# A change to a kernel

A Trainium2 kernel in raw Bass. Each change is traced through the code before it is run; then its result is given, and at the end why.

## The inputs

From the reference program:

~~~python
kernel_name = 'mk_adaln_d1_jaxref_r4_f00bca'
_drawn_inputs = setup_inputs
def setup_inputs(seed: int=0):
    np.random.seed(seed)
    _w = jnp.asarray
    def _L0_attn_setup():
        import jax, jax.numpy as jnp
        import numpy as np
        EPS = 1e-08
        def _combine(c1, c2):
            a1, b1 = c1
            a2, b2 = c2
            return (a1 * a2, a2 * b1 + b2)
        key = jax.random.key(seed)
        ks = jax.random.split(key, 5)
        B, S, D = (4, 512, 256)
        H = 2 * D
        x = jax.random.normal(ks[0], (B, S, D), dtype=jnp.float32)
        rms_scale = jnp.ones((D,), dtype=jnp.float32)
        split_scale = jax.random.uniform(ks[1], (D,), dtype=jnp.float32)
        W_K = jax.random.normal(ks[2], (D, H), dtype=jnp.float32) * D ** (-0.5)
        W_ugg = jax.random.normal(ks[3], (D, 3 * H), dtype=jnp.float32) * D ** (-0.5)
        W_out = jax.random.normal(ks[4], (H, D), dtype=jnp.float32) * H ** (-0.5)
        return {'x': x, 'rms_scale': rms_scale, 'split_scale': split_scale, 'W_K': W_K, 'W_ugg': W_ugg, 'W_out': W_out}
    _L0_attn_in = _L0_attn_setup()
    def _L0_ffn_setup():
        import jax, jax.numpy as jnp
        import numpy as np
        N_EMBED = 256
        FFN_HIDDEN = 1024
        NUM_EXPERTS = 8
        TOP_K = 2
        key = jax.random.key(seed)
        ks = jax.random.split(key, 8)
        d, f, E = (N_EMBED, FFN_HIDDEN, NUM_EXPERTS)
        s_d = 1.0 / np.sqrt(d)
        s_f = 1.0 / np.sqrt(f)
        return {'x': jax.random.normal(ks[0], (2, 512, d), dtype=jnp.float32), 'Wg': jax.random.uniform(ks[1], (d, E), jnp.float32, -s_d, s_d), 'bg': jax.random.uniform(ks[2], (E,), jnp.float32, -s_d, s_d), 'W1': jax.random.uniform(ks[3], (E, d, f), jnp.float32, -s_d, s_d), 'b1': jax.random.uniform(ks[4], (E, f), jnp.float32, -s_d, s_d), 'W2': jax.random.uniform(ks[5], (E, f, d), jnp.float32, -s_f, s_f), 'b2': jax.random.uniform(ks[6], (E, d), jnp.float32, -s_f, s_f)}
    _L0_ffn_in = _L0_ffn_setup()
    _L0_c = _w((lambda *s: np.random.randn(*s).astype(np.float32) * 0.05)(4, 256))
    _L0_wmod = _w((lambda *s: np.random.randn(*s).astype(np.float32) * 0.05)(256, 6 * 256) * 256 ** (-0.5))
    _d = {'L0_attn_x': _L0_attn_in['x'], 'L0_attn_rms_scale': _L0_attn_in['rms_scale'], 'L0_attn_split_scale': _L0_attn_in['split_scale'], 'L0_attn_W_K': _L0_attn_in['W_K'], 'L0_attn_W_ugg': _L0_attn_in['W_ugg'], 'L0_attn_W_out': _L0_attn_in['W_out'], 'L0_ffn_Wg': _L0_ffn_in['Wg'], 'L0_ffn_bg': _L0_ffn_in['bg'], 'L0_ffn_W1': _L0_ffn_in['W1'], 'L0_ffn_b1': _L0_ffn_in['b1'], 'L0_ffn_W2': _L0_ffn_in['W2'], 'L0_ffn_b2': _L0_ffn_in['b2'], 'L0_c': _L0_c, 'L0_wmod': _L0_wmod}
    _x0 = _d['L0_attn_x']
    _d['L0_attn_x'] = jax.random.normal(jax.random.fold_in(jax.random.key(seed), 1), (4, 1024, 256), dtype=_x0.dtype)
    del _x0
    return _d
def setup_inputs(seed=0):
    import zlib
    import numpy as np
    out = dict(_drawn_inputs(seed))
    spreads = {'L0_attn_rms_scale': (1.0, 0.6)}
    factors = {'L0_attn_split_scale': 4.433,
     'L0_attn_W_K': 8.0,
     'L0_ffn_bg': 8.0,
     'L0_ffn_b1': 25.42,
     'L0_ffn_b2': 8.0}
    for name, (base, spread) in spreads.items():
        noise = np.random.default_rng([zlib.crc32(name.encode()), seed]).standard_normal(out[name].shape)
        drawn = base * np.exp(spread * noise) if base else spread * noise
        out[name] = jnp.asarray(drawn.astype(out[name].dtype))
    for name, factor in factors.items():
        out[name] = (out[name] * factor).astype(out[name].dtype)
    return out
~~~

## The kernel

This version passes the check below. Parts that the changes do not touch are left out, as marked.

~~~python
from contextlib import ExitStack
import concourse.bass as bass
from concourse import mybir
F32 = mybir.dt.float32
F32R = mybir.dt.float32r
BF16 = mybir.dt.bfloat16
I32 = mybir.dt.int32
ALU = mybir.AluOpType
ACT = mybir.ActivationFunctionType
AX = mybir.AxisListType.X
D = 256
H = 512
E = 8
FF = 1024
NF = FF // 128
T = 512
TE = 256
MW = 8
DW = D + MW
NG = 8
NB = 4
TOK = NG * T
CAP = TOK
MAGIC = 0x5F3759DF
KINDS = (("in_gated", 2), ("u_gated", 1), ("k_ready", 0), ("out_gated", 3))
X_LOADED = ("x_loaded0", "x_loaded1", "x_loaded2")
SEMAPHORES = (
    "x_loaded0", "x_loaded1", "x_loaded2", "wk_loaded", "wugg_loaded", "wout_loaded", "wmod_loaded", "wmod2_loaded",
    "vec_loaded", "gate_loaded", "b2_loaded", "const_made", "iota_made", "vec_turned", "vec_copied", "c_sigmoid",
    "c_silu", "scale_made", "mod_made", "mod0_copied", "mod_copied", "mod_guarded", "mod_written", "mod_loaded0",
    "mod_loaded1", "mod_loaded2", "zero_made", "pads_zeroed", "w_high", "w_low", "wout_high", "wout_low", "b1_copied",
    "x_stats", "x_scaled", "h_ready", "h_squared", "rms_ready", "xn_ready", "xn_turned", "xn_high", "xn_low",
    "h_gated", "main_done", "in_gated", "k_ready", "out_gated", "u_gated", "w_ready", "scanned",
    "o_gated", "o_high", "o_low", "o_low_last", "projected", "y_added", "x2_ready", "x2_stored0", "x2_stored1",
    "x2_stats", "x2_scaled", "x2_scaled_last", "h2_ready", "h2_ready_last", "h2_turned", "h2t_copied", "logits_done",
    "chosen", "ranked", "ranks_read", "places_ready", "sent0", "sent1", "sent2", "counted", "late_ready",
# ... lines 37 to 44 stand in the diff
    out_rows = out.rearrange("b s d -> (b s) d")
    Xd = nc.dram_tensor("disp_x", (E * CAP + E * 256, DW), F32, kind="Internal").ap()
    Xm = Xd.rearrange("r (q c) -> (r q) c", c=MW)
    modd = nc.dram_tensor("mod_rows", (NB, 6 * D), F32, kind="Internal").ap()
    def rows(t, g):
        return t[g * T:(g + 1) * T, :].rearrange("(j p) d -> p j d", p=128)
    with ExitStack() as ctx:
        def sb(stack, name, shape, dt=F32):
            return stack.enter_context(nc.sbuf_tensor(name, shape, dt))
        h2all = sb(ctx, "h2all", [128, 4 * NG, DW])
        wraw0 = sb(ctx, "wraw", [128, 4096])
        mb = sb(ctx, "mb", [128, 3, 6 * D])
        x2b = sb(ctx, "x2b", [128, 2, 4, D])
        ident = sb(ctx, "ident", [128, 128])
        upper = sb(ctx, "upper", [128, 128], BF16)
        ones = sb(ctx, "ones", [128, 128], BF16)
        zcol = sb(ctx, "zcol", [128, 1])
        vrow = sb(ctx, "vrow", [76, 128])
        vT = sb(ctx, "vT", [128, 76])
        sv = sb(ctx, "sv", [128, 2])
        sgc = sb(ctx, "sgc", [128, 8])
        scT = sb(ctx, "scT", [128, 2, NB])
        wg = sb(ctx, "wg", [128, 2, E])
        bgb = sb(ctx, "bgb", [128, E])
        ioi = sb(ctx, "ioi", [128, 210], I32)
# ... lines 70 to 85 left out
        pos = sb(ctx, "pos", [128, 2, 4 * NG], I32)
# ... lines 87 to 91 left out
        prei = sb(ctx, "prei", [128, 2, E], I32)
        nf = sb(ctx, "nf", [128, 2, E])
        few = sb(ctx, "few", [128, 1], I32)
        gl = sb(ctx, "gl", [128, 1])
        lateint = sb(ctx, "lateint", [1, 1], I32)
        ncmp = sb(ctx, "ncmp", [128, 2, E, 14])
        kf2 = sb(ctx, "kf2", [128, 2, E])
        kpk = sb(ctx, "kpk", [128, 2], I32)
        kf = sb(ctx, "kf", [128, E])
        nmint = sb(ctx, "nmint", [128, E], I32)
        tp = [ctx.enter_context(nc.psum_tensor(f"tp{i}", [128, 512], F32)) for i in range(2)]
        mm = [ctx.enter_context(nc.psum_tensor(f"mm{i}", [128, 512], F32)) for i in range(4)]
        yb = [ctx.enter_context(nc.psum_tensor(f"yb{i}", [128, 512], F32)) for i in range(2)]
# ... lines 105 to 119 left out
            cy = sb(p1, "cy", [128, 4])
            og = sb(p1, "og", [128, 2, T])
            oh = sb(p1, "oh", [128, 3, T], F32R)
            ol = sb(p1, "ol", [128, 3, T], F32R)
            h2T = sb(p1, "h2T", [128, 2, T])
        with ExitStack() as p2:
            SH = [None, None]
            SL = [None, None]
            for i in range(2):
                SH[i] = sb(p2, f"SH{i}", [128, 4096], F32R)
                SL[i] = sb(p2, f"SL{i}", [128, 4096], F32R)
            xin = sb(p2, "xin", [128, 2, DW])
            xm = sb(p2, "xm", [128, 2, MW])
            tokb = sb(p2, "tokb", [128, 2], I32)
            wsl = sb(p2, "wsl", [128, 3, 2, 2])
            wB = sb(p2, "wB", [128, 2])
            nom = sb(p2, "nom", [128, 2])
            gbr = sb(p2, "gbr", [128, 2, D])
            fh = sb(p2, "fh", [128, 2, TE], F32R)
            fl = sb(p2, "fl", [128, 2, TE], F32R)
            h32 = sb(p2, "h32", [128, 2, TE])
# ... lines 141 to 146 stand in the diff
        modr = x2f[0:NB, 0:6 * D]
        mtmp = x2f[0:NB, 6 * D:8 * D].rearrange("p (a d) -> p a d", a=2)
        h2f = h2all[:, :, :].rearrange("p a d -> p (a d)")
        wmod_sb = h2f[:, 0:12 * D].rearrange("p (c n) -> p c n", c=2)
        wo_raw = h2f[:, 12 * D:16 * D].rearrange("p (c n) -> p c n", c=4)
        zfill = h2all[:, 31, :]
        wraw = [wraw0[:, :], h2f[:, 0:4096]]
        wat = wraw[0].rearrange("p (c n) -> p c n", c=2)
        em8 = iof[:, 0:32].rearrange("p (j e) -> p j e", j=4)
        ebase = iof[:, 32:64].rearrange("p (j e) -> p j e", j=4)
        thr = iof[:, 64:176].rearrange("p (e m) -> p e m", e=E)
        tq = iof[:, 176:178]
        nom0 = iof[:, 178:180]
        p32 = iof[:, 196:204].rearrange("p (h i) -> p h i", h=2)
        dump = iof[:, 180:196].rearrange("p (j e) -> p j e", j=2)
        S = {name: ctx.enter_context(nc.semaphore("s_" + name)) for name in SEMAPHORES}
        own = {"dve_a": 0, "dve_b": 0, "dve_c": 0, "act_own": 0, "pool_own": 0}
        def past(e, name, n):
            if n > 0:
                e.wait_ge(S[name], n)
        def bc(ap, j):
            return ap.unsqueeze(1).to_broadcast([128, j, ap.shape[-1]])
# ... lines 169 to 184 left out
        def mod(b, n):
            return mb[:, b % 3, n * D:(n + 1) * D]
# ... lines 187 to 230 left out
        def counter(e, engine, names):
            rl = {k: e.alloc_register(f"{engine}_{k}") for k in names}
            for r in rl.values():
                e.reg_mov(r, 0)
            def due(name, by):
                e.reg_add(rl[name], rl[name], by)
                e.wait_ge(S[name], rl[name])
                if engine in ("pool", "sp"):
                    e.sem_inc(S["tick_" + engine], 1)
            return rl, due
        def pads_put(e, n):
            for j in range(2):
                e.indirect_dma_start(out=Xm, out_offset=bass.IndirectOffsetOnAxis(ap=prei[:, j, n:n + 1], axis=0),
                                     in_=prem[:, j, :], in_offset=None).then_inc(S["pads_sent1" if n else "pads_sent0"], 16)
        def sp_program(e):
# ... lines 246 to 258 left out
            e.dma_start(wmod_sb[:, :, 0:512], wmod[:, 0:512].rearrange("(c p) n -> p c n", p=128))\
                .then_inc(S["wmod_loaded"], 16)
            e.dma_start(wat[:, :, 0:H], W_K.rearrange("(c p) n -> p c n", p=128)).then_inc(S["wk_loaded"], 16)
            e.dma_start(wmod_sb[:, :, 512:1536], wmod[:, 512:1536].rearrange("(c p) n -> p c n", p=128))\
                .then_inc(S["wmod2_loaded"], 16)
            e.dma_start(wat[:, :, H:4 * H], W_ugg.rearrange("(c p) n -> p c n", p=128)).then_inc(S["wugg_loaded"], 16)
            e.dma_start(wo_raw, W_out.rearrange("(c p) n -> p c n", p=128)).then_inc(S["wout_loaded"], 16)
            e.dma_start(wg[:, :, :], Wg.rearrange("(c p) n -> p c n", p=128)).then_inc(S["gate_loaded"], 16)
            e.dma_start(bgb[:, :], bg.partition_broadcast(128)).then_inc(S["gate_loaded"], 16)
            e.dma_start(xb[:, 1, :, :], rows(x_rows, 1)).then_inc(S["x_loaded1"], 16)
            e.dma_start(xb[:, 2, :, :], rows(x_rows, 2)).then_inc(S["x_loaded2"], 16)
            e.wait_ge(S["mod_guarded"], 1)
            e.dma_start(modd, modr).then_inc(S["mod_written"], 16)
            e.wait_ge(S["mod_written"], 16)
            e.dma_start(mb[:, 0, 2 * D:6 * D], modd[0, 2 * D:6 * D].partition_broadcast(128))\
                .then_inc(S["mod_loaded0"], 16)
            for b in range(1, 3):
                e.dma_start(mb[:, b, :], modd[b, :].partition_broadcast(128)).then_inc(S[f"mod_loaded{b}"], 16)
            e.wait_ge(S["zero_made"], 1)
            for n in range(E):
                e.dma_start(Xd[n * CAP:n * CAP + 128, :], zfill).then_inc(S["pads_zeroed"], 16)
            e.wait_ge(S["w_low"], 4)
# ... lines 281 to 293 stand in the diff
            e.wait_ge(S["x2_scaled"], NG - 1)
            e.wait_ge(S["x2_scaled_last"], 1)
            e.wait_ge(S["x2_stored0"], 16 * (NG // 2))
            e.wait_ge(S["x2_stored1"], 16 * (NG // 2))
            e.dma_start(b2b[:, :, :].rearrange("p e d -> p (e d)"),
                        b2.rearrange("e d -> (e d)").partition_broadcast(128)).then_inc(S["b2_loaded"], 16)
            r_pos, r_at, r_last = (e.alloc_register("sp_" + k) for k in ("pos", "at", "last"))
            rl, due = counter(e, "sp", ("rows_turned", "meta_copied"))
            def load(rows_of):
                due("rows_turned", 2)
                due("meta_copied", 1)
                for j in range(2):
                    e.dma_start(xin[:, j, :], rows_of(j)).then_inc(S["rows_loaded"], 16)
            r_late = e.alloc_register("sp_late")
            e.wait_ge(S["late_ready"], 1)
            e.reg_load(r_late, lateint[0:1, 0:1])
            e.reg_mov(r_last, CAP - 128)
            e.wait_ge(S["sent0"], 16 * 8 * 4)
            e.wait_ge(S["sent1"], 16 * 8 * 2)
            e.wait_ge(S["pads_sent0"], 32)
            with e.If_ne(r_late, 0):
                e.wait_ge(S["sent2"], 16 * 8 * 2)
                e.wait_ge(S["counts_ready"], 1)
                e.reg_load(r_last, nmint[0:1, 0:1])
            e.sem_inc(S["rows_turned"], 2)
            e.sem_inc(S["meta_copied"], 1)
            for n in range(E):
# ... lines 321 to 324 left out
                e.reg_mov(r_pos, 0)
                def rows_of(j):
                    e.reg_alu(r_at, r_pos, r_last, ALU.min)
                    e.reg_add(r_at, r_at, n * CAP)
                    e.reg_add(r_pos, r_pos, 128)
                    return Xd[bass.ds(e.snap(r_at, min_val=0, max_val=E * CAP - 128), 128), :]
                def tile(first, parts):
                    load(rows_of)
                    if first and n == 0:
                        e.wait_ge(S["counts_ready"], 2)
                        e.reg_load(r_last, nmint[0:1, n:n + 1])
                    if first and n + 2 < E:
# ... lines 337 to 348 left out
        def pool_program(e):
# ... lines 350 to 375 left out
            e.iota(prem[:, :, 4].bitcast(I32), [[128, 2]], base=0, channel_multiplier=1).then_inc(S["meta_made"], 1)
            e.iota(prem[:, :, 5].bitcast(I32), [[0, 2]], base=5, channel_multiplier=0).then_inc(S["meta_made"], 1)
            e.wait_ge(S["vec_copied"], 1)
            e.tensor_tensor(sv[:, :], vT[:, 64:66], vT[:, 66:68], ALU.mult).then_inc(S["scale_made"], 1)
            e.wait_ge(S["c_sigmoid"], 1)
            e.tensor_tensor(scT[:, :, :].rearrange("p c b -> p b c"), vT[:, 68:76].rearrange("p (b c) -> p b c", b=NB),
                            sgc[:, :].rearrange("p (b c) -> p b c", b=NB), ALU.mult).then_inc(S["c_silu"], 1)
            e.wait_ge(S["iota_made"], 6 + E // 2)
            e.tensor_copy(iof[:, 0:196], ioi[:, 0:196]).then_inc(S["iota_made"], 1)
            def token_columns():
# ... lines 386 to 389 left out
                e.iota(h2all[:, :, D + 4].bitcast(I32), [[128, 4 * NG]], base=0, channel_multiplier=1)\
                    .then_inc(S["meta_made"], 1)
                e.iota(h2all[:, :, D + 5].rearrange("p (b t) -> p b t", b=NB).bitcast(I32), [[6, NB], [0, 8]], base=5,
                       channel_multiplier=0).then_inc(S["meta_made"], 1)
            def ln1_modulate(g):
# ... lines 395 to 401 left out
                link(e, e.tensor_tensor(hg, hg, bc(mod(b, 1), 4), ALU.mult), "pool_own")
                e.tensor_tensor(hg, hg, bc(mod(b, 0), 4), ALU.add).then_inc(S["h_ready"], 1)
# ... lines 404 to 407 left out
            def gate_y(g):
# ... lines 409 to 411 left out
                e.tensor_tensor(x2b[:, g % 2, :, :], x2b[:, g % 2, :, :], bc(mod(b, 2), 4), ALU.mult)\
                    .then_inc(S["h_gated"], 1)
            def ln2_modulate(g):
# ... lines 415 to 417 left out
                link(e, e.tensor_tensor(hv, hv, bc(mod(b, 4), 4), ALU.mult), "pool_own")
                e.tensor_tensor(hv, hv, bc(mod(b, 3), 4), ALU.add).then_inc(S["h2_ready"], 1)
            def send(g, half):
# ... lines 421 to 425 left out
                for j in range(4 * g + 2 * half, 4 * g + 2 * half + 2):
                    for p in (pos[:, 0, :], pos[:, 1, :]):
                        e.indirect_dma_start(out=Xd, out_offset=bass.IndirectOffsetOnAxis(ap=p[:, j:j + 1], axis=0),
                                             in_=h2all[:, j, :], in_offset=None).then_inc(S[name], 16)
# ... lines 430 to 440 left out
                low_of_o(4 * g)
                if 2 <= g < NG - 1:
                    ln2_modulate(g - 2)
                if g == 3:
                    e.wait_ge(S["pad_places"], 1)
                    e.wait_ge(S["pads_zeroed"], 16 * E)
                    pads_put(e, 0)
                if g >= 1:
                    gate_y(g - 1)
                low_of_o(4 * g + 1)
                if g >= 3:
                    send(g - 3, 0)
                low_of_o(4 * g + 2)
            g = NG - 1
            send(g - 3, 1)
            ln2_modulate(g - 1)
            send(g - 2, 0)
            send(g - 2, 1)
            for q in range(5, 8):
                split_low(e, 0, q)
            send(g - 1, 0)
# ... lines 462 to 468 stand in the diff
                due("meta_copied", 1)
                for j in range(2):
                    e.indirect_dma_start(out=gbr[:, j, :], out_offset=None, in_=modd.rearrange("b (n d) -> (b n) d", d=D),
                                         in_offset=bass.IndirectOffsetOnAxis(ap=xm[:, j, 5:6].bitcast(I32), axis=0))\
# ... lines 473 to 481 stand in the diff
            gather()
            e.wait_ge(S["pad_places"], 2)
            e.wait_ge(S["few_ready"], 1)
            r_few = e.alloc_register("pool_few")
            e.reg_load(r_few, few[0:1, 0:1])
            with e.If_ne(r_few, 0):
                for n in range(1, E):
                    pads_put(e, n)
                e.wait_ge(S["pads_sent1"], 32 * (E - 1))
            e.sem_inc(S["pads_done"], 1)
            for n in range(E):
                def tile(first, parts):
                    if first and n + 1 < E:
# ... lines 495 to 509 stand in the diff
                e.wait_ge(S[("wk_loaded", "wugg_loaded")[part]], 16)
                e.wait_ge(S["scale_made"], 1)
                e.activation(WH[:, k, cols], wat[:, k, cols], ACT.Copy, scale=sv[:, k:k + 1]).then_inc(S["w_high"], 1)
            def mod_rows(n):
                e.wait_ge(S["mod_made"], n + 3)
                e.activation(modr[:, n * 512:(n + 1) * 512], mm[n][0:NB, :], ACT.Copy).then_inc(S["mod_copied"], 1)
            def ln1_scale(g):
                e.wait_ge(S["x_stats"], g + 1)
                past(e, "y_added", g - 2)
                for j in range(4):
                    i = e.activation(hb[:, g % 3, j, :], xb[:, g % 3, j, :], ACT.Identity,
                                     scale=rsn[:, g % 2, 0, j:j + 1], bias=rsn[:, g % 2, 1, j:j + 1])
                i.then_inc(S["x_scaled"], 1)
            def ln1_square(g):
                e.wait_ge(S["h_ready"], g + 1)
                past(e, "xn_turned", 2 * g)
                past(e, "rms_ready", g - 1)
                for j in range(4):
                    i = e.activation(xnb[:, j, :], hb[:, g % 3, j, :], ACT.Square, accum_out=ss[:, g % 2, j:j + 1])
                i.then_inc(S["h_squared"], 1)
            def ln1_xn(g):
# ... lines 531 to 539 left out
            def gates(g, hc):
# ... lines 541 to 546 left out
                link(e, e.activation(kb[:, hc, 0:1], kb[:, hc, T:T + 1] if g % 2 else zcol[:, :], ACT.Copy), "act_own")
# ... lines 548 to 636 left out
            rl, due = counter(e, "act", ("layer1_done", "hidden_low", "layer2_done", "rows_turned"))
            def part():
                for k in range(2):
                    due("rows_turned", 1)
                    e.activation(fh[:, k, :], tp[k][:, 0:TE], ACT.Copy).then_inc(S["rows_high"], 1)
            e.reg_mov(rl["rows_turned"], 2)
            e.sem_inc(S["gelu_done"], 4)
# ... lines 644 to 648 left out
            for n in range(E):
                def tile(first, parts):
                    c_ = slice(0, 128 * parts)
                    for f in range(NF):
                        due("layer1_done", 1)
                        due("hidden_low", 1)
                        due("layer2_done", 1)
                        bias = b1T[:, n * NF + f:n * NF + f + 1]
                        e.activation(h32[:, f % 2, c_], mm[f % 4][:, c_], ACT.Gelu_apprx_tanh, bias=bias)
                        e.activation(hh[:, f, c_], mm[f % 4][:, c_], ACT.Gelu_apprx_tanh, bias=bias)\
                            .then_inc(S["gelu_done"], 1)
                        if first and n + 1 < E and f >= 4:
# ... lines 661 to 663 left out
        def pe_program(e):
# ... lines 665 to 692 left out
            def project(g, hc):
# ... lines 694 to 700 left out
                for j in range(4):
                    o = yb[j // 2][:, (j % 2) * D:(j % 2 + 1) * D]
# ... lines 703 to 707 left out
            def turn_h2(g):
                e.wait_ge(S["h2_ready"], min(g + 1, NG - 1))
# ... lines 710 to 729 left out
            def rank(g):
# ... lines 731 to 742 left out
                e.matmul(o, ones[:, :], bc(csum[:, :], 4), start=False, stop=True,
# ... lines 744 to 749 left out
            for to, c0 in ((mm[3], D), (yb[0], 0)):
# ... lines 751 to 775 left out
                    rank(g - 3)
                if last:
                    turn_h2(g - 2)
                main(g, 2)
                project(g, 0)
                if last:
                    logits(g - 2)
                main_part(g, 3, 0)
                if not last:
                    turn_xn(g + 1)
                main_part(g, 3, 1)
                project(g, 1)
            g = NG - 1
            rank(g - 2)
            project(g, 2)
            project(g, 3)
            turn_h2(g - 1)
            logits(g - 1)
            turn_h2(g)
            rank(g - 1)
            logits(g)
# ... lines 797 to 803 stand in the diff
                    for j in range(2):
                        i = e.transpose(tp[k][:, j * 128:(j + 1) * 128], xin[:, j, k * 128:(k + 1) * 128], ident[:, :])
                    i.then_inc(S["rows_turned"], 1)
            e.reg_mov(rl["hidden_low"], 2)
            e.sem_inc(S["layer2_done"], NF)
            turn()
            ks = []
            for n in range(E):
                s = n % 2
                w1h, w1l = (t[s][:, 0:2048].rearrange("p (c n) -> p c n", c=2) for t in (SH, SL))
                w2h, w2l = (t[s][:, 2048:4096].rearrange("p (c n) -> p c n", c=NF) for t in (SH, SL))
                split_done(e, n)
                def layer1(f, parts):
                    due("gelu_done", 1)
                    for k in range(2):
                        for t, (a, b) in enumerate(((w1h, fh), (w1h, fl), (w1l, fh))):
                            i = e.matmul(mm[f % 4][:, 0:TE], a[:, k, f * 128:(f + 1) * 128], b[:, k, :],
                                         start=(k == 0 and t == 0), stop=(k == 1 and t == 2))
# ... lines 822 to 828 stand in the diff
                            i = e.matmul(yb[0][:, j * D:(j + 1) * D], a[:, f, j * 128:(j + 1) * 128], b[:, f, :],
                                         start=(f == 0 and j == 0 and t == 0), stop=(f == NF - 1 and t == 2),
                                         skip_group_check=True)
                    i.then_inc(S["layer2_done"], 1)
                def tile(first, parts):
                    due("rows_low", 2)
                    for f in range(NF):
                        layer1(f, parts)
                        if f >= 4:
                            layer2(f - 4, parts)
                    layer2(NF - 4, parts)
                    if first and n == 0:
                        e.wait_ge(S["counts_ready"], 2)
                        ks.extend(counts_of(e))
                    turn()
                    for f in range(NF - 3, NF):
                        layer2(f, parts)
                tiles(e, ks, n, tile)
        def dve_program(e):
            def rsqrt(v, y, a):
                yield from lk(e, e.tensor_scalar(a.bitcast(I32), v.bitcast(I32), 1, None, ALU.logical_shift_right), "dve_a")
                yield from lk(e, e.tensor_scalar(y.bitcast(I32), a.bitcast(I32), -1, MAGIC, ALU.mult, ALU.add), "dve_a")
                for _ in range(3):
                    yield from lk(e, e.tensor_tensor(a, y, y, ALU.mult), "dve_a")
                    yield from lk(e, e.scalar_tensor_tensor(a, a, -0.5, v, ALU.mult, ALU.mult), "dve_a")
                    yield from lk(e, e.scalar_tensor_tensor(y, a, 1.5, y, ALU.add, ALU.mult), "dve_a")
            def moments(src, q, y, free, free_n, ready):
                for j in range(4):
                    i = e.bn_stats(bst[:, q, j, :], src[:, j, :])
                yield from lk(e, i, "dve_a")
                for j in range(4):
                    i = e.bn_aggr(mv[:, q, j, :], bst[:, q, j, :])
                yield from lk(e, i, "dve_a")
                v, a = nt[:, 2 * q, :], nt[:, 2 * q + 1, :]
                yield from lk(e, e.tensor_scalar(v, mv[:, q, :, 1], 1e-5, None, ALU.add), "dve_a")
                past(e, free, free_n)
                yield from rsqrt(v, y[:, 0, :], a)
                e.scalar_tensor_tensor(y[:, 1, :], mv[:, q, :, 0], -1.0, y[:, 0, :], ALU.mult, ALU.mult)\
# ... lines 867 to 870 left out
            def ln1_norm(g):
                e.wait_ge(S["h_squared"], g + 1)
                v, y, a, d = (nt[:, q, :] for q in range(4, 8))
                yield from lk(e, e.tensor_scalar(v, ss[:, g % 2, :], 1.0 / D, 1e-34, ALU.mult, ALU.max), "dve_a")
                yield from rsqrt(v, y, a)
                yield from lk(e, e.tensor_tensor(d, v, y, ALU.mult), "dve_a")
                yield from lk(e, e.tensor_scalar(d, d, 1e-8, None, ALU.add), "dve_a")
                past(e, "xn_ready", g - 1)
                e.reciprocal(rin[:, g % 2, :], d).then_inc(S["rms_ready"], 1)
            def weights_low(part, k):
                cols = kinds_of(part)
                e.wait_ge(S["w_high"], 2 * part + k + 1)
                e.scalar_tensor_tensor(WL[:, k, cols], wat[:, k, cols], sv[:, k:k + 1], WH[:, k, cols].bitcast(F32),
                                       ALU.mult, ALU.subtract).then_inc(S["w_low"], 1)
            def mod_guards():
                def guard(n, t, name):
                    m = modr[:, n * D:(n + 1) * D]
                    yield from lk(e, e.scalar_tensor_tensor(t, m, -1.0, m, ALU.mult, ALU.max), name)
                    yield from lk(e, e.tensor_scalar(m, m, 0.0, 2.0, ALU.is_ge, ALU.mult), name)
                    yield from lk(e, e.tensor_scalar(t, t, 0.25, None, ALU.max), name)
                    yield from lk(e, e.scalar_tensor_tensor(m, m, -1.0, t, ALU.add, ALU.mult), name)
# ... lines 892 to 895 left out
                weave(guard(2, mtmp[:, 0, :], "dve_a"), guard(5, mtmp[:, 1, :], "dve_b"))
                e.sem_inc(S["mod_guarded"], 1)
# ... lines 898 to 902 left out
            def recur(g, hc):
# ... lines 904 to 906 left out
                e.tensor_tensor(ub[:, :], mm[1][:, :], sgi[:, n % 2, :], ALU.mult).then_inc(S["u_gated"], 1)
                e.wait_ge(S["k_ready"], n + 1)
                e.wait_ge(S["u_gated"], n + 1)
                e.scalar_tensor_tensor(ub[:, :], kb[:, hc, 1:T + 1], 1.0, ub[:, :], ALU.subtract, ALU.mult)\
                    .then_inc(S["w_ready"], 1)
                e.wait_ge(S["w_ready"], n + 1)
                e.tensor_tensor_scan(ob[:, :], kb[:, hc, 0:T], ub[:, :], cy[:, hc:hc + 1] if g % 2 else 0.0,
                                     ALU.mult, ALU.add).then_inc(S["scanned"], 1)
                e.wait_ge(S["scanned"], n + 1)
                if g % 2 == 0:
                    link(e, e.tensor_copy(cy[:, hc:hc + 1], ob[:, T - 1:T]), "dve_a")
                e.wait_ge(S["out_gated"], n + 1)
                past(e, "o_low", n - 1)
                e.tensor_tensor(og[:, n % 2, :], ob[:, :], sgo[:, n % 2, :], ALU.mult).then_inc(S["o_gated"], 1)
            def add_y(g):
# ... lines 922 to 925 left out
                for q in range(2):
                    i = e.tensor_tensor(x2b[:, g % 2, 2 * q:2 * q + 2, :], hb[:, g % 3, 2 * q:2 * q + 2, :],
                                        yb[q][:, :].rearrange("p (j d) -> p j d", j=2), ALU.subtract)
# ... lines 929 to 936 left out
            def top2(g):
# ... lines 938 to 942 left out
                def first(src, mx, to):
                    yield from lk(e, e.tensor_tensor(rt[:, 0, :, :], src, wide(mx), ALU.is_equal), "dve_b")
                    yield from lk(e, e.tensor_tensor(rt[:, 0, :, :], rt[:, 0, :, :], em8, ALU.mult), "dve_b")
                    yield from lk(e, e.tensor_reduce(rmin[:, :], rt[:, 0, :, :], AX, ALU.min), "dve_b")
                    yield from lk(e, e.tensor_tensor(to, em8, wide(rmin[:, :]), ALU.is_equal), "dve_b")
                yield from lk(e, e.tensor_tensor(Lg[:, :, :], at_logits(g).rearrange("p (j e) -> p j e", j=4),
                                                 bc(bgb[:, :], 4), ALU.add), "dve_b")
                yield from lk(e, e.tensor_reduce(m1, Lg[:, :, :], AX, ALU.max), "dve_b")
                yield from first(Lg[:, :, :], m1, sel1)
                yield from lk(e, e.scalar_tensor_tensor(rt[:, 1, :, :], sel1, -3e38, Lg[:, :, :], ALU.mult, ALU.add), "dve_b")
                yield from lk(e, e.tensor_reduce(m2, rt[:, 1, :, :], AX, ALU.max), "dve_b")
                yield from first(rt[:, 1, :, :], m2, sel2)
# ... lines 955 to 960 left out
            def gate_weights(g):
                hm = h2all[:, 4 * g:4 * g + 4, :]
                e.wait_ge(S["gate_sigmoid"], g + 1)
                yield from lk(e, e.tensor_scalar(exw[:, :, :], sgw[:, :, :], -1.0, 1.0, ALU.mult, ALU.add), "dve_c")
                yield from lk(e, e.reciprocal(exw[:, :, :], exw[:, :, :]), "dve_c")
                yield from lk(e, e.tensor_tensor(exw[:, :, :], sgw[:, :, :], exw[:, :, :], ALU.mult), "dve_c")
                yield from lk(e, e.tensor_reduce(wsum[:, 0, :], exw[:, :, 0:E], AX, ALU.add), "dve_c")
                yield from lk(e, e.scalar_tensor_tensor(wsum[:, 1, :], wsum[:, 0, :], 1e-8, exw[:, :, E],
                                                        ALU.mult, ALU.add), "dve_c")
                yield from lk(e, e.tensor_scalar(wsum[:, 1, :], wsum[:, 1, :], 1.0, None, ALU.add), "dve_c")
                yield from lk(e, e.reciprocal(hm[:, :, D], wsum[:, 1, :]), "dve_c")
                e.tensor_tensor(hm[:, :, D + 1], exw[:, :, E], hm[:, :, D], ALU.mult).then_inc(S["weights_ready"], 1)
            def place(g):
# ... lines 974 to 983 left out
                yield from lk(e, e.tensor_tensor(rt[:, 3, :, :], rt[:, 2, :, :], sel1, ALU.mult), "dve_b")
                hm = h2all[:, 4 * g:4 * g + 4, :]
                e.wait_ge(S["meta_made"], 7)
                yield from lk(e, e.tensor_reduce(hm[:, :, D + 2], rt[:, 3, :, :], AX, ALU.add), "dve_b")
                yield from lk(e, e.tensor_tensor(rt[:, 3, :, :], rt[:, 2, :, :], sel2, ALU.mult), "dve_b")
                yield from lk(e, e.tensor_reduce(hm[:, :, D + 3], rt[:, 3, :, :], AX, ALU.add), "dve_b")
# ... lines 990 to 992 left out
                yield from lk(e, e.tensor_reduce(kf[:, :], selb[:, :, :].rearrange("p j e -> p e j"), AX, ALU.add), "dve_b")
                e.tensor_tensor(csum[:, :], csum[:, :], kf[:, :], ALU.add).then_inc(S["counted"], 1)
            def pads_go(n0, n1):
                t, x_, v = (prex[:, q, :, n0:n1] for q in range(1, 4))
                dmp = dump[:, :, n0:n1]
                link(e, e.tensor_tensor(t, x_, dmp, ALU.subtract), "dve_a")
                link(e, e.tensor_tensor(t, t, v, ALU.mult), "dve_a")
                link(e, e.tensor_tensor(t, t, dmp, ALU.add), "dve_a")
                e.tensor_scalar(prei[:, :, n0:n1], t, float(DW // MW), float(D // MW), ALU.mult, ALU.add)\
                    .then_inc(S["pad_places"], 1)
            def pads():
                x_, v = prex[:, 2, :, :], prex[:, 3, :, :]
                link(e, e.tensor_tensor(x_, rt[:, 2, 0:2, :], tq.unsqueeze(2).to_broadcast([128, 2, E]), ALU.subtract),
                     "dve_a")
                link(e, e.tensor_tensor(v, x_, ebase[:, 0:2, :], ALU.is_ge), "dve_a")
                link(e, e.scalar_tensor_tensor(v, selb[:, 0:2, :], 0.5, v, ALU.is_lt, ALU.mult), "dve_a")
                pads_go(0, 1)
            def pads_where():
                a, x_, v = (prex[:, q, :, :] for q in (0, 2, 3))
                link(e, e.tensor_tensor(a, ebase[:, 0:2, :], bc(nf[:, 0, :], 2), ALU.add), "dve_a")
                link(e, e.tensor_tensor(a, x_, a, ALU.is_ge), "dve_a")
                link(e, e.tensor_tensor(v, v, a, ALU.mult), "dve_a")
                pads_go(1, E)
            def counts():
                e.wait_ge(S["total_counted"], 1)
                link(e, e.tensor_copy(nf[:, 0, :], yb[1][:, 0:E]), "dve_a")
                link(e, e.tensor_scalar(nf[:, 1, :], nf[:, 0, :], -128.0, None, ALU.add), "dve_a")
                e.tensor_scalar(nmint[:, :], nf[:, 1, :], 0.0, None, ALU.max).then_inc(S["counts_ready"], 1)
                link(e, e.tensor_tensor(ncmp[:, :, :, :], nf[:, :, :].unsqueeze(3).to_broadcast([128, 2, E, 14]),
                                        thr.unsqueeze(1).to_broadcast([128, 2, E, 14]), ALU.is_gt), "dve_a")
                link(e, e.tensor_reduce(kf2[:, :, :], ncmp[:, :, :, :], AX, ALU.add), "dve_a")
                link(e, e.scalar_tensor_tensor(kf2[:, 0, :], kf2[:, 0, :], 2.0, kf2[:, 1, :], ALU.add, ALU.add), "dve_a")
                link(e, e.tensor_tensor(kf2[:, 0, :], kf2[:, 0, :], iof[:, 196:204], ALU.mult), "dve_a")
                link(e, e.tensor_reduce(kf[:, 0:2], kf2[:, 0, :].rearrange("p (h i) -> p h i", h=2), AX, ALU.add), "dve_a")
                e.tensor_copy(kpk[:, :], kf[:, 0:2]).then_inc(S["counts_ready"], 1)
                link(e, e.tensor_reduce(kf[:, 2:3], nf[:, 1, :], AX, ALU.min), "dve_a")
# ... lines 1029 to 1031 left out
            e.tensor_scalar(mb[:, 0, D:2 * D], mm[3][:, 0:D], 1.0, None, ALU.add).then_inc(S["mod0_copied"], 1)
            e.wait_ge(S["mod_made"], 2)
            e.tensor_copy(mb[:, 0, 0:D], yb[0][:, 0:D]).then_inc(S["mod0_copied"], 1)
            e.wait_ge(S["mod0_copied"], 2)
            e.wait_ge(S["x_scaled"], 1)
            link(e, e.tensor_tensor(hb[:, 0, :, :], hb[:, 0, :, :], bc(mod(0, 1), 4), ALU.mult), "dve_a")
            e.tensor_tensor(hb[:, 0, :, :], hb[:, 0, :, :], bc(mod(0, 0), 4), ALU.add).then_inc(S["h_ready"], 1)
# ... lines 1039 to 1080 left out
            add_y(g)
            e.wait_ge(S["y_added"], NG)
            e.tensor_tensor(x2b[:, g % 2, :, :], x2b[:, g % 2, :, :], bc(mod(g // 2, 2), 4), ALU.mult)\
                .then_inc(S["h_gated"], 1)
            add_x(g)
            weave(ln2_stats(g))
            e.wait_ge(S["x2_stats"], NG)
            for j in range(4):
                i = e.tensor_scalar(h2all[:, 4 * g + j, 0:D], x2b[:, g % 2, j, :], rsn2[:, g % 2, 0, j:j + 1],
                                    rsn2[:, g % 2, 1, j:j + 1], ALU.mult, ALU.add)
            i.then_inc(S["x2_scaled_last"], 1)
            e.wait_ge(S["x2_scaled_last"], 1)
            hv = h2all[:, 4 * g:4 * g + 4, 0:D]
            link(e, e.tensor_tensor(hv, hv, bc(mod(g // 2, 4), 4), ALU.mult), "dve_a")
            e.tensor_tensor(hv, hv, bc(mod(g // 2, 3), 4), ALU.add).then_inc(S["h2_ready_last"], 1)
            weave(top2(g - 1))
            weave(place(g - 1), gate_weights(g - 1))
            for q in range(0, 2):
                split_low(e, 0, q)
            weave(top2(g))
            weave(place(g), gate_weights(g))
# ... lines 1102 to 1108 stand in the diff
            def mark(ins):
                ins.then_inc(S["dve_c"], 1)
            def part():
                for k in range(2):
                    due("rows_high", 1)
                    e.tensor_tensor(fl[:, k, :], tp[k][:, 0:TE], fh[:, k, :].bitcast(F32), ALU.subtract)\
                        .then_inc(S["rows_low"], 1)
            def columns():
# ... lines 1117 to 1123 stand in the diff
            pads_where()
            for n in range(E):
                if n == 0:
                    e.wait_ge(S["b2_loaded"], 16)
                def tile(first, parts):
                    a, b, c_ = (wsl[:, q, :, :] for q in range(3))
                    at = xm[:, :, 2:4]
                    small = {
                        1: lambda: e.tensor_tensor(a, at, nom[:, :].unsqueeze(2).to_broadcast([128, 2, 2]), ALU.is_ge),
                        2: lambda: e.scalar_tensor_tensor(b, at, float((n + 1) * CAP), a, ALU.is_lt, ALU.mult),
# ... lines 1134 to 1139 stand in the diff
                        due("dve_c", 1)
                    for f in range(NF):
                        due("gelu_done", 1)
                        w_ = slice(0, 128 * parts)
                        e.tensor_tensor(hl[:, f, w_], h32[:, f % 2, w_], hh[:, f, w_].bitcast(F32), ALU.subtract)\
                            .then_inc(S["hidden_low"], 1)
                        if f in small:
                            if f > 1:
                                due("dve_c", 1)
                            mark(small[f]())
                        if first and n == 0 and f == 4:
                            ks.extend(counts_of(e))
                        if first and n + 1 < E:
                            if f < 4:
                                split_high(e, n + 1, f)
                            if f in (2, 3, 5, 6):
                                split_low(e, n + 1, (2, 3, 5, 6).index(f))
                    if first and n + 1 < E:
# ... lines 1158 to 1176 stand in the diff
        @block.sync
        def _(e):
            sp_program(e)
        @block.gpsimd
        def _(e):
            pool_program(e)
        @block.scalar
        def _(e):
            act_program(e)
        @block.tensor
        def _(e):
            pe_program(e)
        @block.vector
        def _(e):
            dve_program(e)
INPUTS = ("L0_attn_x", "L0_attn_rms_scale", "L0_attn_split_scale", "L0_attn_W_K", "L0_attn_W_ugg", "L0_attn_W_out",
          "L0_ffn_Wg", "L0_ffn_bg", "L0_ffn_W1", "L0_ffn_b1", "L0_ffn_W2", "L0_ffn_b2", "L0_c", "L0_wmod")
def kernel(**inputs):
    import numpy as np
    import concourse.bacc as bacc
    from concourse.bass_utils import run_bass_kernel_spmd as run
# ... lines 1198 to 1207 left out
~~~

## The check

Each version is built for the chip and then run in the instruction-level simulator with its race detector on. The run must end, and the outputs must be finite and agree with the reference within bounds. A version can fail by a data race, a semaphore race, a deadlock, NaN or inf, wrong values, a read of memory that it has not written, or a refusal by the build. The simulator fills memory that was never written with NaN and refuses most reads of bytes that still belong to an earlier tile. The race detector takes semaphore waits and drains, with what follows from them, as order. Queue order serves between TensorE's matmuls and transposes, except in the row-tile case below; on another engine it does not order a compute instruction's write after an earlier compute instruction's read, whatever the distance. It also counts as data races, when nothing orders them, two engines on one PSUM bank and 32-partition quadrant, reads included; two matmuls from different row tiles of one tiling mode into one bank and quadrant; and two Pool instructions in which different Q7 cores both read or both write the same 16 partitions, the cores being counted from each operand's start partition. A wait on an engine's compute instruction covers its earlier compute instructions. Most reads of SBUF or PSUM bytes last written under another tensor's name are refused, padding included.

## Change 1, to the kernel above

~~~diff
--- before.py
+++ after.py
@@ -37,8 +37,8 @@
     "total_counted", "counts_ready", "gate_diff", "gate_sigmoid", "weights_ready", "pad_places", "pads_sent0",
     "pads_sent1", "few_ready", "pads_done", "meta_made", "meta_copied", "gb_loaded", "tick_pool", "tick_sp",
     "raw_loaded0", "raw_loaded1", "split_high1", "split_high2", "split_low1", "split_low2", "rows_loaded",
-    "rows_turned", "rows_high", "rows_low", "layer1_done", "gelu_done", "hidden_low", "layer2_done", "y_ready",
-    "y_sent", "y_free", "dve_a", "dve_b", "dve_c", "act_own", "pool_own",
+    "rows_turned", "rows_high", "rows_low", "layer1_done", "gelu_done", "hidden_low", "layer2_done", "y_taken",
+    "y_ready", "y_sent0", "y_sent1", "dve_a", "dve_b", "dve_c", "act_own", "pool_own",
 )
 def build(nc, x, rms, split, W_K, W_ugg, W_out, Wg, bg, W1, b1, W2, b2, c, wmod, out):
     x_rows = x.rearrange("b s d -> (b s) d")
@@ -141,6 +141,8 @@
             hh = sb(p2, "hh", [128, NF, TE], F32R)
             hl = sb(p2, "hl", [128, NF, TE], F32R)
             ysb = sb(p2, "ysb", [128, 2, D])
+            ytmp = sb(p2, "ytmp", [128, 2, D])
+            tokn = sb(p2, "tokn", [128, 2], I32)
             b1T = sb(p2, "b1T", [128, E * NF])
         x2f = x2b[:, :, :, :].rearrange("p a j d -> p (a j d)")
         b2b = x2f.rearrange("p (e d) -> p e d", e=E)
@@ -281,13 +283,13 @@
             load_w1(0)
             load_w2(0)
             for g in range(NG):
+                if g == 2:
+                    e.wait_ge(S["h2_ready"], 2)
+                    e.dma_start(mb[:, 0, :], modd[3, :].partition_broadcast(128)).then_inc(S["mod_loaded0"], 16)
                 e.wait_ge(S["x2_ready"], g + 1)
                 e.dma_start(rows(out_rows, g), x2b[:, g % 2, :, :]).then_inc(S[f"x2_stored{g % 2}"], 16)
                 if g + 3 < NG:
                     e.dma_start(xb[:, g % 3, :, :], rows(x_rows, g + 3)).then_inc(S[X_LOADED[g % 3]], 16)
-                if g == 2:
-                    e.wait_ge(S["h2_ready"], 2)
-                    e.dma_start(mb[:, 0, :], modd[3, :].partition_broadcast(128)).then_inc(S["mod_loaded0"], 16)
             e.wait_ge(S["sent0"], 16 * 8 * 4)
             load_w1(1)
             load_w2(1)
@@ -462,7 +464,7 @@
             send(g - 1, 1)
             send(g, 0)
             send(g, 1)
-            rl, due = counter(e, "pool", ("y_ready", "meta_copied", "y_sent", "gb_loaded"))
+            rl, due = counter(e, "pool", ("y_ready", "meta_copied", "y_sent0", "y_sent1", "gb_loaded"))
             e.wait_ge(S["counts_ready"], 2)
             ks = counts_of(e)
             def gather():
@@ -473,9 +475,8 @@
                         .then_inc(S["gb_loaded"], 16)
             def add(j):
                 e.indirect_dma_start(out=out_rows, out_offset=bass.IndirectOffsetOnAxis(ap=tokb[:, j:j + 1], axis=0),
-                                     in_=ysb[:, j, :], in_offset=None, compute_op=ALU.add).then_inc(S["y_sent"], 16)
-            e.sem_inc(S["y_free"], 1)
-            e.reg_mov(rl["y_ready"], 1)
+                                     in_=ysb[:, j, :], in_offset=None, compute_op=ALU.add)\
+                    .then_inc(S["y_sent1" if j else "y_sent0"], 16)
             e.wait_ge(S["x2_stored0"], 16 * (NG // 2))
             e.wait_ge(S["x2_stored1"], 16 * (NG // 2))
             e.reg_mov(rl["meta_copied"], 1)
@@ -495,15 +496,23 @@
                         for q in range(5, 8):
                             split_low(e, n + 1, q)
                     due("y_ready", 1)
+                    if not (first and n == 0):
+                        due("y_sent0", 0)
+                        due("y_sent1", 0)
                     add(0)
+                    if parts == 2:
+                        due("y_ready", 1)
                     gather()
-                    due("y_sent", 16)
                     if parts == 2:
+                        due("y_sent0", 16)
                         add(1)
-                        due("y_sent", 16)
-                    e.sem_inc(S["y_free"], 1)
+                        e.reg_add(rl["y_sent1"], rl["y_sent1"], 16)
+                    else:
+                        e.reg_add(rl["y_sent0"], rl["y_sent0"], 16)
                 tiles(e, ks, n, tile)
             due("gb_loaded", 32)
+            due("y_sent0", 0)
+            due("y_sent1", 0)
         def act_program(e):
             def weights_high(part, k):
                 cols = kinds_of(part)
@@ -797,7 +806,7 @@
             rank(g)
             e.wait_ge(S["counted"], NG)
             e.matmul(yb[1][:, 0:E], ones[:, :], csum[:, :], start=True, stop=True).then_inc(S["total_counted"], 1)
-            rl, due = counter(e, "pe", ("gelu_done", "hidden_low", "y_ready", "rows_loaded", "rows_low"))
+            rl, due = counter(e, "pe", ("gelu_done", "hidden_low", "y_taken", "rows_loaded", "rows_low"))
             def turn():
                 due("rows_loaded", 32)
                 for k in range(2):
@@ -822,7 +831,7 @@
                     i.then_inc(S["layer1_done"], 1)
                 def layer2(f, parts):
                     if f == 0:
-                        due("y_ready", 1)
+                        due("y_taken", 1)
                     due("hidden_low", 1)
                     for j in range(parts):
                         for t, (a, b) in enumerate(((hh, w2h), (hh, w2l), (hl, w2h))):
@@ -1102,7 +1111,7 @@
             for q in range(2, 5):
                 split_low(e, 0, q)
             counts()
-            rl, due = counter(e, "dve", ("gelu_done", "rows_high", "layer2_done", "y_free", "rows_loaded", "gb_loaded", "dve_c"))
+            rl, due = counter(e, "dve", ("gelu_done", "rows_high", "layer2_done", "y_taken", "y_sent0", "y_sent1", "rows_loaded", "gb_loaded", "dve_c"))
             e.reg_mov(rl["gelu_done"], 4)
             e.reg_mov(rl["layer2_done"], NF)
             e.reg_mov(rl["dve_c"], own["dve_c"])
@@ -1117,7 +1126,8 @@
                 due("rows_loaded", 32)
                 e.tensor_copy(xm[:, :, :], xin[:, :, D:DW]).then_inc(S["meta_copied"], 1)
             e.sem_inc(S["hidden_low"], 2)
-            e.sem_inc(S["y_ready"], 1)
+            e.sem_inc(S["y_taken"], 1)
+            e.reg_mov(rl["y_taken"], 1)
             ks = []
             part()
             columns()
@@ -1134,6 +1144,7 @@
                         3: lambda: e.tensor_tensor(c_, b, xm[:, :, 0:2], ALU.mult),
                         4: lambda: e.tensor_reduce(wB[:, :], c_, AX, ALU.add),
                         5: lambda: e.tensor_scalar(nom[:, :], nom[:, :], float(TE), None, ALU.add),
+                        6: lambda: e.tensor_copy(tokn[:, :], xm[:, :, 4].bitcast(I32)),
                     }
                     if first:
                         mark(e.tensor_scalar(nom[:, :], nom0, float(n * CAP), None, ALU.add))
@@ -1158,19 +1169,20 @@
                         split_low(e, n + 1, 4)
                     due("dve_c", 1)
                     part()
-                    due("y_free", 1)
-                    mark(e.tensor_copy(tokb[:, :], xm[:, :, 4].bitcast(I32)))
-                    due("dve_c", 1)
                     due("gb_loaded", 32)
                     columns()
                     due("layer2_done", NF)
-                    mark(e.tensor_tensor(ysb[:, 0:parts, :], yb[0][:, 0:parts * D].rearrange("p (j d) -> p j d", j=parts),
-                                         bc(b2b[:, n, :], parts), ALU.add))
-                    due("dve_c", 1)
+                    e.tensor_tensor(ytmp[:, 0:parts, :], yb[0][:, 0:parts * D].rearrange("p (j d) -> p j d", j=parts),
+                                    bc(b2b[:, n, :], parts), ALU.add).then_inc(S["y_taken"], 1)
+                    due("y_taken", 1)
                     for j in range(parts):
-                        i = e.scalar_tensor_tensor(ysb[:, j, :], ysb[:, j, :], wB[:, j:j + 1], gbr[:, j, :],
-                                                   ALU.mult, ALU.mult)
-                    i.then_inc(S["y_ready"], 1)
+                        sent = "y_sent1" if j else "y_sent0"
+                        if not (first and n == 0):
+                            due(sent, 16)
+                        mark(e.tensor_copy(tokb[:, j:j + 1], tokn[:, j:j + 1]))
+                        due("dve_c", 1)
+                        e.scalar_tensor_tensor(ysb[:, j, :], ytmp[:, j, :], wB[:, j:j + 1], gbr[:, j, :],
+                                               ALU.mult, ALU.mult).then_inc(S["y_ready"], 1)
                 tile(True, 2)
                 more_tiles(e, ks, n, tile)
         block = ctx.enter_context(nc.Block())
~~~

### Trace

1. The diff, in order.
 - SEMAPHORES: `y_free` and `y_sent` go; `y_taken`, `y_sent0`, `y_sent1` come.
 - SBUF in p2: `ytmp` [128,2,256] fp32 and `tokn` [128,2] int32, ahead of `b1T`.
 - SP: at g == 2 the reload of `mb[:, 0, :]` moves ahead of the wait on `x2_ready`, the store and the x load.
 - Pool: counter names; per-half add semaphores; initial `y_free` increment and `y_ready` offset removed; new waits in `tile`; two final waits.
 - PE: `layer2(0)` waits on `y_taken` instead of `y_ready`.
 - DVE: counter names, `y_taken` primed, `small[6]` fills `tokn`, bias add goes to `ytmp`, and the tail does `tokb` and `ysb` per half.

2. Space and placement. The growth is 2048 + 8 bytes per partition. The large visible ctx buffers are `h2all` 33792, `wraw` 16384, `mb` 18432 and `x2b` 8192, so 76800. p2 is 65536 for SH/SL plus about 31 KiB with the new tensors. Usable SBUF is about 208 KiB by the Trainium skill, "SBUF — State Buffer"; some ctx lines are left out, but the margin is far above the growth. `b1T` shifts by about 2 KiB, and p1 and p2 share addresses. The write of `b1T` and part of p1 are left out, so whether the shift matters is undecided here. `ytmp` and `tokn` are first written inside tile 0, after the whole first phase feeds `counts` and the layer matmuls.

3. SP reload: could the earlier wait on `h2_ready` >= 2 block the store that frees something it needs? Pool at g=3 issues `ln2_modulate(1)`, then `gate_y(2)`. `x2_ready` >= 3 needs the third `h_gated`, which `gate_y(2)` gives. So `x2_ready` 3 already lies behind `ln2_modulate(1)` on Pool, and the new position asks for nothing that the old next wait did not. No cycle arises.

4. Does the reload overwrite slot 0 of `mb` under a reader? Slot 0 serves b=0, groups 0 and 1. `ln1_modulate(1)`, `gate_y(0)`, `gate_y(1)`, `ln2_modulate(0)` all precede `ln2_modulate(1)` on Pool, and the wait on its increment covers them. DVE's group 0 reads feed `h_ready` 1, and through the main chain the x2 of group 0. The next user is b=3, whose load makes `mod_loaded0` 32. `x2_ready` contributed nothing to this protection.

5. `y_ready` counts. Pool's register starts at 0 and the priming increment of 1 is gone. DVE now increments once per half. Tile 0, two halves: Pool waits 1, adds half 0, waits 2, gathers. A one-half tile: DVE gives one, Pool waits once. Tile 1 of two halves: 3 and 4. The totals agree for every mix.

6. `y_taken` counts. DVE does `e.sem_inc(S["y_taken"], 1)` and sets its register to 1. PE waits 1 at tile 0's `layer2(0)`; the bias add raises it to 2; DVE waits 2; PE waits 2 in tile 1. Could PE pass 1 by the bias add's increment? That add waits for `layer2_done`, which follows PE's wait. The wait in tile 1 also comes after the only DVE read of `yb[0]`, now the bias add, so bank `yb[0]` is not shared between engines. DVE's later instructions read `ytmp`, not PSUM.

7. `y_sent0` and `y_sent1`. Tile 0: DVE skips both waits; `ysb` and `tokb` have no reader. Pool skips the zero-step waits, issues `add(0)`, waits `y_sent0` 16, issues `add(1)` and moves its register for `y_sent1` to 16. Tile 1: DVE waits `y_sent0` 16 before half 0 and `y_sent1` 16 before half 1. Pool waits for both at 16, then issues `add(0)`.
 With one half in tile 1: Pool's `y_sent0` register goes to 32 without a wait, `y_sent1` stays at 16. DVE moved only `y_sent0`. Tile 2, two halves: DVE waits 32 and 16; Pool waits 32 and 16 before its add. A following two-half tile gives 48 and 32. No drift.

8. Are two accumulating DMAs ever in flight on `out_rows`? The Trainium skill, "DMA: Bandwidth & Descriptors", warns that an accumulate beside another access loses data unless the earlier semaphore is awaited. `add(1)` follows `due("y_sent0", 16)`; the next `add(0)` follows both zero-step waits; the end waits for both. Each semaphore also has at most one DMA in flight, so partial counts from a later one cannot meet a wait. The x2 stores are waited before the tiles.

9. `gbr`. Pool's gather for tile t+1 overwrites both halves. With two halves it follows the second `y_ready`, thus both readers; with one half only half 0 was read. It also waits on `meta_copied`, which `columns()` gives before the tail of tile t, so no cycle: what DVE's halves need of Pool, the adds of earlier tiles and the gather for tile t, was issued earlier by Pool. In tile t+1 DVE waits `gb_loaded` before reading `gbr`.

10. `tokn`. It reads `xm[:, :, 4]` at f=6. The previous `columns()` wrote `xm`; the bias add after it was awaited by `due("y_taken", 1)`, covering it. For tile 0 the links in `pads_where()` cover it. The next `columns()` overwrites `xm` after the final `due("dve_c", 1)`, which completes `small[6]`. Rewriting `tokn` next tile comes behind awaited marks, past the `tokb` copies. Token numbers below 4096 survive an fp32 copy path.

11. `dve_c`. Marks at f=1..6 give six; dues at f=2..6 and after the loop give six. The `nom` mark keeps its own due. Each half adds one mark and one due. All balanced.

12. Unwaited DVE reads: the last `scalar_tensor_tensor` of a tile reads `ytmp`, `wB`, `gbr`. `wB` is rewritten at f=4; by then the due at f=2 has awaited `small[1]`, later than that read. `ytmp` is rewritten still later. `ysb[:, j]` and `tokb[:, j:j+1]` are rewritten only after the semaphore of their own add; half 0 may be written while half 1's DMA reads, but the bytes are disjoint.

13. Waits lost with `y_free`: they protected `tokb` and `ysb`, now guarded per half. Pool's `split_low` for n+1 still follows a `y_ready` from the last tile of n-1, itself after all its `layer2_done`, so PE is done with that weight slot. New operands are SBUF on DVE, with one PSUM input in the bias add, which is legal.

14. Weighing: no printed line yields a fault. The riskiest new access is the overwrite of `ysb` and `tokb` half by half while Pool's adds run; `due(sent, 16)` closes it, and the mixed one- and two-half counts hold. The residual doubt is the shift of `b1T` over left-out p1 lines. The forecast is that the version passes.

Verdict before the run: it passes the check (chance of passing: 85 in 100).

### Result

The version passed the check. It also gave the right result on a Trainium2 chip.

## Why change 1 passed

A near version failed with a data race:

~~~text
RaceCondition: Single-core race (core 0)
WRITE(xm) without proper synchronization with prior op READ(xm) that updates s_gb_loaded to 16, but this WRITE only waited on s_gb_loaded >= 0.
Prior Instruction I-1417 :  PL DMACopy out=[dt.float32@gbr_set:[[512, 128], [1, 256]]] in=[dt.float32@mod_rows_set:[[256, 24], [1, 256]], dt.int32@xm_set+5:[[16, 128], [1, 1]], R[Pool_last_index_1415]] queue=qPoolDynamic mode=Copy oob_is_err=True cce_op=AluOpType.bypass single_packet=False ant_dge_precooked=False  update:S[s_gb_loaded]+=16
[cut]
~~~

From that version to this one:

~~~diff
--- before.py
+++ after.py
@@ -1170,9 +1170,9 @@
                     due("dve_c", 1)
                     part()
+                    due("gb_loaded", 32)
                     columns()
                     due("layer2_done", NF)
                     e.tensor_tensor(ytmp[:, 0:parts, :], yb[0][:, 0:parts * D].rearrange("p (j d) -> p j d", j=parts),
                                     bc(b2b[:, n, :], parts), ALU.add).then_inc(S["y_taken"], 1)
-                    due("gb_loaded", 32)
                     due("y_taken", 1)
                     for j in range(parts):
~~~

The easiest place to break is `xm`. Pool's `gather()` reads `xm[:, j, 5:6]` as DMA indices and signals `gb_loaded`. DVE's `columns()` rewrites all of `xm` with the next tile's columns. In the passing version `due("gb_loaded", 32)` stands before that call. In tile 0 it waits for 32, so both DMAs of the initial gather have finished. In the next tile it waits for 64, and so on.

The near version put the same wait after `columns()`. In tile 0 DVE had then waited for nothing on `gb_loaded`. The message says so: the write of `xm` "only waited on s_gb_loaded >= 0", against a Pool DMA read that brings the semaphore to 16. In the next tile only 32 would have been awaited where 64 is needed (not run).

The late position still covers the later read of `gbr`, so it guards one of the two uses. The change removes the neighbouring `y_free` wait but leaves this one in place, as in the starting kernel. The deciding rule comes from the message and the stated check: a compute instruction's overwrite needs a wait or an explicit drain that covers the DMA's read. The `ysb` and `tokb` halves are guarded separately by `due(sent, 16)`.

The trace in hindsight. The counts in steps 5 to 8 and step 11 recount correctly and support the pass. The gap is in steps 9 and 10. Step 9 uses the `gb_loaded` wait only for DVE's read of `gbr`. Step 10 clears the overwrite of `xm` against DVE's own read at `small[6]`, but leaves out Pool's index reads. Step 14 therefore ranks `ysb` and `tokb` as riskiest and misses the access that the near run exposes.

Step 2 left the `b1T` shift open because lines were left out; the pass settles it for the tested run.

To carry over. When waits around a buffer refill are moved or removed, list the indirect DMAs that read the buffer as indices, and check that their completion is awaited before the refill as well as before their result is used.
